# A change to a kernel

A Trainium2 kernel in raw Bass. Each change is traced through the code before it is run; then its result is given, and at the end why.

## The inputs

From the reference program:

~~~python
kernel_name = 'mk_dlrm_tower_d1_rec_r8_5dce54'
~~~

The reference program's inputs, by name, type and shape:

~~~text
dense_ctx: float32 [2048, 16]
ids: int32 [2048, 32]
tbl_0: float32 [1250, 256]
tbl_1: float32 [1000, 256]
tbl_2: float32 [1000, 256]
tbl_3: float32 [1000, 256]
tbl_4: float32 [12500, 256]
tbl_5: float32 [1250, 256]
tbl_6: float32 [1250, 256]
tbl_7: float32 [1000, 256]
tbl_8: float32 [12500, 256]
tbl_9: float32 [1000, 256]
tbl_10: float32 [1250, 256]
tbl_11: float32 [1000, 256]
tbl_12: float32 [12500, 256]
tbl_13: float32 [1000, 256]
tbl_14: float32 [1000, 256]
tbl_15: float32 [1000, 256]
tbl_16: float32 [12500, 256]
tbl_17: float32 [12500, 256]
tbl_18: float32 [1250, 256]
tbl_19: float32 [1000, 256]
tbl_20: float32 [1000, 256]
tbl_21: float32 [1000, 256]
tbl_22: float32 [12500, 256]
tbl_23: float32 [1250, 256]
tbl_24: float32 [1250, 256]
tbl_25: float32 [1000, 256]
tbl_26: float32 [1000, 256]
tbl_27: float32 [12500, 256]
tbl_28: float32 [1000, 256]
tbl_29: float32 [12500, 256]
tbl_30: float32 [1000, 256]
tbl_31: float32 [1000, 256]
W_top1: float32 [512, 512]
b_top1: float32 [512]
W_top2: float32 [512, 256]
b_top2: float32 [256]
W_top3: float32 [256, 1]
~~~

## The kernel

This version passes the check below.

~~~python
import concourse.bass as bass
from concourse import mybir
from concourse.alu_op_type import AluOpType as ALU
from contextlib import ExitStack
F32 = mybir.dt.float32
F32R = mybir.dt.float32r
I32 = mybir.dt.int32
U32 = mybir.dt.uint32
ACT = mybir.ActivationFunctionType
P = 128
B = 2048
N = 32
D = 256
C = 16
H1 = 512
H2 = 256
PAIRS = N * (N - 1) // 2
FEAT = PAIRS + C
PAIR_AT = [r * (2 * N - r - 1) // 2 for r in range(N)]
KD = D // P
KF = FEAT // P
K1 = H1 // P
K2 = H2 // P
SELECTED = (26, 28, 30, 31)
NM = len(SELECTED)
NG = N - NM
ORDER = [f for f in range(N) if f not in SELECTED] + list(SELECTED)
VM = 1000
KV = -(-VM // P)
V_LAST = VM - (KV - 1) * P
STEP = 32
FPG = P // STEP
TILES = N // FPG
STEPS = B // STEP
BANKS = 2
TPB = TILES // BANKS
BANK = [TPB, NG // FPG - TPB]
SPB = P // N
BPU = STEP // SPB // BANKS
GROUP = 512
GROUPS = B // GROUP
SPG = GROUP // STEP
BPG = GROUP // SPB
UPG = SPG * BANKS
LOT = 256
LOTS = B // LOT
SPL = LOT // STEP
ALL_ROUNDS = SPL // 2
UPL = UPG * LOT // GROUP
HOTS = KV // 2
PIECES = NM * 2
WHOLE, EARLY, LATE = (0, BPG), (0, 96), (96, 32)
FILL = {"t1": 0, "t2": 8, "l1": 12, "l2": 16, "l3": 18}
FILLS = (4, 15)
INSIDE = 100
def run_plan(t1, pairs, t2, l1, l2, l3):
    return ([("t1", n, INSIDE + t1) for n in range(8)] + [("pair", n, u) for n, u in enumerate(pairs)]
            + [("t2", n, u) for n, u in enumerate(t2)]
            + [("l1" + "ab"[h % 2], h // 2, u) for h, u in enumerate(l1)]
            + [("l2" + "ab"[h % 2], h // 2, u) for h, u in enumerate(l2)] + [("l3", 0, l3)])
DENSE_PLAN = run_plan(0, [0, 1, 1, 2, 2, 3, 3, 4], [4, 4, 6, 6], [8, 10, 12, 14, 16, 18, 20, 22],
                      [24, 26, 28, 30], 31)
FINAL_PLAN = run_plan(0, [0, 1, 1, 2, 2, 3, 3, 4], [4, 4, 6, 6], [8, 8, 10, 10, 12, 12, 14, 14],
                      [16, 16, 17, 17], 19)
EARLY_PLAN = run_plan(24, [24, 24, 24, 24, 24, 25, 25, 25], [25, 25, 26, 26],
                      [27, 27, 28, 28, 29, 29, 30, 30], [30, 30, 31, 31], 31)
SELECT_AT = [1, 3, 5, 7, 9, 11, 13, 14]
PAIRED = [8 - max(r for r in range(N) if PAIR_AT[r] <= (KF - 1 - n) * P) // 4 for n in range(KF)]
def plan_of(g):
    last = isinstance(g, int) and g == GROUPS - 1
    pieces = []
    if isinstance(g, int) and g == 0:
        pieces += [("split", f, max(0, SELECT_AT[2 * f] - 3), 1, 0) for f in range(NM)]
    else:
        pieces += [(k, n, u, g - 1, WHOLE) for k, n, u in (FINAL_PLAN if last else DENSE_PLAN)]
    if last:
        pieces += [(k, n, u, g, EARLY) for k, n, u in EARLY_PLAN]
    for half in range(1 if last else 2):
        lot = g * 2 + half + 1
        for p, at in enumerate(SELECT_AT):
            pieces.append(("sel", p, half * UPL + at, lot, half))
            pieces += [("hot", p * HOTS + c, half * UPL + at - 1, lot, half) for c in range(HOTS)]
    plan = {}
    for kind, n, unit, d, part in sorted(pieces, key=lambda x: x[0] == "hot"):
        plan.setdefault(unit, []).append((kind, n, d, part))
    return plan
def late_plan():
    steps = [(k, n) for n in range(8) for k in ("t1", "pair")]
    return steps + [(k, n) for k, n, _ in DENSE_PLAN if k not in ("t1", "pair")]
def owner(fill):
    return 0 if fill < FILL["t2"] and fill % 2 == 0 else 1
def count_of(d, fill):
    return d * FILLS[owner(fill)] + ((fill // 2 if fill < FILL["t2"] else fill - FILL["t2"] + 4) + 1)
def units_until(d, part):
    if part is WHOLE:
        return d * UPG + UPG
    return (GROUPS - 1) * UPG + (part[0] + part[1]) // BPU
def emptied(wait, done, d, fill):
    wait(done[owner(fill)], count_of(d, fill))
def dlrm_tower(nc, table, ids, base, ident, ids_m, chunk_row, ctx_rows, w1, b1, w2, b2, w3, y):
    stack = ExitStack()
    with stack:
        def sb(name, shape, dt=F32):
            return stack.enter_context(nc.sbuf_tensor(name, shape, dt))
        def ps(name, cols=512):
            return stack.enter_context(nc.psum_tensor(name, [P, cols], F32))
        def sem(name):
            return stack.enter_context(nc.semaphore(name))
        ids_sb = sb("ids_sb", [P, STEPS * TILES], I32)
        base_sb = sb("base_sb", [P, TILES])
        ident_sb = sb("ident_sb", [P, P])
        chunk_row_sb = sb("chunk_row_sb", [P, KV])
        ids_m_sb = sb("ids_m_sb", [P, 2, NM, LOT], I32)
        ctx_sb = sb("ctx_sb", [P, GROUPS, SPB, C])
        w1_sb = sb("w1_sb", [P, KF, H1])
        b1_sb = sb("b1_sb", [P, K1])
        w2_sb = sb("w2_sb", [P, K1, H2])
        b2_sb = sb("b2_sb", [P, K2])
        w3_sb = sb("w3_sb", [P, K2])
        row_at = sb("row_at", [P, 2, TILES], U32)
        rows = sb("rows", [P, 2, TILES, D])
        rows_t = sb("rows_t", [P, 2, 2, KD, STEP * N], F32R)
        tab_hi = sb("tab_hi", [P, NM, KV, D], F32R)
        tab_lo = sb("tab_lo", [P, NM, KV, D], F32R)
        hot = sb("hot", [P, HOTS, LOT], F32R)
        sel_t = sb("sel_t", [P, 2, KD, NM, LOT])
        gram = sb("gram", [P, N, BPG])
        turned_m = sb("turned_m", [P, SPB, N, N])
        flat = turned_m[:, :, :, :].rearrange("p s j i -> p (s j i)")
        h1 = flat[:, 0:K1 * GROUP].rearrange("p (k n) -> p k n", k=K1)
        h2 = flat[:, K1 * GROUP:(K1 + K2) * GROUP].rearrange("p (k n) -> p k n", k=K2)
        feat = sb("feat", [P, SPB, FEAT])
        feat_t = sb("feat_t", [P, KF, GROUP])
        tab_raw = [flat[:, 0:KV * D], flat[:, KV * D:2 * KV * D],
                   feat_t[:, :, :].rearrange("p k n -> p (k n)"),
                   sel_t[:, 0, :, :, :].rearrange("p k f s -> p (k f s)")]
        tab_raw = [t.rearrange("p (c d) -> p c d", c=KV) for t in tab_raw]
        y_sb = sb("y_sb", [1, GROUP])
        turn_ps = [ps(f"turn_ps{k}") for k in range(KD)]
        gram_ps = [ps(f"gram_ps{i}", 1024) for i in range(2)]
        four_ps = [gram_ps[i][:, j * 512:(j + 1) * 512] for i in range(2) for j in range(2)]
        dense_ps = ps("dense_ps")
        sel_ps = ps("sel_ps")[:, :].rearrange("p (k s) -> p k s", k=KD)
        ids_in, ids_rest_in, ident_in = sem("ids_in"), sem("ids_rest_in"), sem("ident_in")
        tab_in = [sem(f"tab_in{f}") for f in range(NM)]
        chunk_row_in, consts_in = sem("chunk_row_in"), sem("consts_in")
        ids_m_in = [sem(f"ids_m_in{i}") for i in range(2)]
        staged = sem("staged")
        slots_taken = sem("slots_taken")
        landed = [sem(f"landed{i}") for i in range(2 * BANKS)]
        turned = [sem(f"turned{k}") for k in range(KD)]
        kept_hi = [sem(f"kept_hi{k}") for k in range(KD)]
        kept_lo = [sem(f"kept_lo{k}") for k in range(KD)]
        multiplied = sem("multiplied")
        half_kept = sem("half_kept")
        gram_kept = sem("gram_kept")
        split_hi, split_lo = sem("split_hi"), sem("split_lo")
        hot_done = sem("hot_done")
        sel_done = sem("sel_done")
        sel_kept = sem("sel_kept")
        full = [sem(f"full{i}") for i in range(2)]
        done = [sem(f"done{i}") for i in range(2)]
        paired = sem("paired")
        stored = sem("stored")
        block = stack.enter_context(nc.Block())
        @block.sync
        def _(sp):
            early = 2 * TILES
            def load_ids_m(lot, par=None):
                par = lot % 2 if par is None else par
                sp.dma_start(ids_m_sb[:, par, :, :],
                             ids_m[:, bass.ds(lot * LOT, LOT)].partition_broadcast(P)
                             ).then_inc(ids_m_in[par], 16)
            sp.dma_start(ids_sb[:, 0:early], ids[:, 0:early]).then_inc(ids_in, 16)
            sp.dma_start(ids_sb[:, early:], ids[:, early:]).then_inc(ids_rest_in, 16)
            load_ids_m(1)
            for f in range(NM):
                first = table.shape[0] - (NM - f) * VM
                sp.dma_start(tab_raw[f][:, 0:KV - 1, :],
                             table[first:first + (KV - 1) * P, :].rearrange("(c p) d -> p c d", p=P)
                             ).then_inc(tab_in[f], 16)
                sp.dma_start(tab_raw[f][0:V_LAST, KV - 1, :], table[first + (KV - 1) * P:first + VM, :]
                             ).then_inc(tab_in[f], 16)
            load_ids_m(2)
            sp.dma_start(ctx_sb[:, :, :, :],
                         ctx_rows.rearrange("(g t) (s c) -> t g s c", t=BPG, c=C)).then_inc(consts_in, 16)
            sp.dma_start(w1_sb[:, :, :], w1.rearrange("(k p) n -> p k n", p=P)).then_inc(consts_in, 16)
            sp.dma_start(w2_sb[:, :, :], w2.rearrange("(k p) n -> p k n", p=P)).then_inc(consts_in, 16)
            sp.dma_start(b1_sb[:, :], b1).then_inc(consts_in, 16)
            sp.dma_start(b2_sb[:, :], b2).then_inc(consts_in, 16)
            sp.dma_start(w3_sb[:, :], w3).then_inc(consts_in, 16)
            with sp.Fori(1, GROUPS - 1) as g:
                for lot in range(1, 3):
                    sp.wait_ge(hot_done, g * (2 * PIECES * HOTS) + (lot - 2) * (PIECES * HOTS))
                    load_ids_m(g * 2 + lot, lot % 2)
            sp.wait_ge(hot_done, (LOTS - 3) * (PIECES * HOTS))
            load_ids_m(LOTS - 1)
        @block.gpsimd
        def _(pool):
            def gather(r, bank):
                for par in range(2):
                    for c in range(BANKS):
                        pool.wait_ge(staged, r * (2 * BANKS) + (par * BANKS + c + 1))
                        pool.sem_inc(slots_taken, 1)
                        for t in range(TPB * c, TPB * c + bank[c]):
                            nc.gpsimd.indirect_dma_start(
                                out=rows[:, par, t, :], out_offset=None, in_=table,
                                in_offset=bass.IndirectOffsetOnAxis(ap=row_at[:, par, t:t + 1], axis=0),
                            ).then_inc(landed[par * BANKS + c], 16)
            with pool.Fori(0, ALL_ROUNDS) as r:
                gather(r, [TPB] * BANKS)
            with pool.Fori(ALL_ROUNDS, STEPS // 2) as r:
                gather(r, BANK)
        @block.tensor
        def _(pe):
            def turn(par, c, rnd, n):
                tiles = bank_tiles(rnd, c)
                if tiles == BANK[c]:
                    pe.wait_ge(landed[par * BANKS + c],
                               rnd * (16 * BANK[c]) + 16 * (BANK[c] + ALL_ROUNDS * (TPB - BANK[c])))
                else:
                    pe.wait_ge(landed[par * BANKS + c], (rnd + 1) * (16 * TPB))
                for k in range(KD):
                    if not isinstance(n, int) or n > 0:
                        pe.wait_ge(kept_lo[k], n)
                    for t in range(tiles):
                        last = nc.tensor.transpose(turn_ps[k][:, t * P:(t + 1) * P],
                                                   rows[:, par, TPB * c + t, k * P:(k + 1) * P],
                                                   ident_sb[:, :])
                    last.then_inc(turned[k], 1)
            def multiply(par, c, n):
                if c == 0:
                    for k in range(KD):
                        pe.wait_ge(kept_lo[k], n + BANKS)
                if not isinstance(n, int) or n >= 2:
                    pe.wait_ge(gram_kept, n - 1)
                for b in range(BPU):
                    for k in range(KD):
                        at = (c * BPU + b) * P
                        last = nc.tensor.matmul(
                            gram_ps[c][:, b * 2 * P:(b + 1) * 2 * P].rearrange("p (h x) -> p h x", h=2),
                            rows_t[:, par, 0, k, at:at + P], rows_t[:, par, :, k, at:at + P],
                            start=(k == 0), stop=(k == KD - 1))
                last.then_inc(multiplied, 1)
            def select(piece, lot):
                f, half = divmod(piece, 2)
                pe.wait_ge(hot_done, lot * (PIECES * HOTS) + (piece + 1 - PIECES) * HOTS)
                if isinstance(lot, int) and lot == 1 and half == 0:
                    pe.wait_ge(split_lo, 2 * f + 2)
                if half == 0 and (f or not isinstance(lot, int) or lot > 1):
                    pe.wait_ge(sel_kept, lot * NM + (f - NM))
                for k in range(KD):
                    for c in range(HOTS):
                        v = half * HOTS + c
                        rows_v = V_LAST if v == KV - 1 else P
                        for tab in (tab_hi, tab_lo):
                            last = nc.tensor.matmul(
                                sel_ps[:, k, :], tab[0:rows_v, f, v, k * P:(k + 1) * P],
                                hot[0:rows_v, c, :], start=(v == 0 and k == 0 and tab is tab_hi),
                                stop=(v == KV - 1 and k == KD - 1 and tab is tab_lo))
                last.then_inc(sel_done, 1)
            def dense(kind, n, d, part):
                if kind == "pair":
                    return
                kind, half = kind[:2], kind[2:]
                fill = FILL[kind] + n
                bank = bank_for(four_ps, dense_ps, fill, part)
                end = part[0] + part[1]
                cols = SPB * part[1]
                if kind == "t1" and n == 0:
                    pe.wait_ge(gram_kept, units_until(d, part))
                if half != "b":
                    if fill > FILL["t2"] and part is not LATE:
                        emptied(pe.wait_ge, done, d, fill - 1)
                    elif fill >= 4 and (kind == "t1" or part is LATE):
                        emptied(pe.wait_ge, done, d, fill - 4)
                    elif kind == "t2" and (not isinstance(d, int) or d > 0):
                        pe.wait_ge(done[1], d * FILLS[1])
                if kind == "t1":
                    for c in range(4):
                        j = N - 4 * (n + 1) + c
                        last = nc.tensor.transpose(bank[0:end, c * P:(c + 1) * P],
                                                   gram[:, j, 0:end], ident_sb[:, :])
                elif kind == "t2":
                    pe.wait_ge(paired, d * 8 + PAIRED[n])
                    k = KF - 1 - n
                    for c in range(SPB):
                        last = nc.tensor.transpose(bank[:, c * P:c * P + end],
                                                   feat[0:end, c, k * P:(k + 1) * P],
                                                   ident_sb[0:end, 0:end])
                elif kind == "l1":
                    if half != "b":
                        emptied(pe.wait_ge, done, d, FILL["l1"] - 1)
                    for k in halves(KF, half):
                        last = nc.tensor.matmul(bank[:, 0:cols], w1_sb[:, k, n * P:(n + 1) * P],
                                                feat_t[:, k, 0:cols], start=(k == 0), stop=(k == KF - 1))
                elif kind == "l2":
                    if half != "b":
                        emptied(pe.wait_ge, done, d, FILL["l2"] - 1)
                    for k in halves(K1, half):
                        last = nc.tensor.matmul(bank[:, 0:cols], w2_sb[:, k, n * P:(n + 1) * P],
                                                h1[:, k, 0:cols], start=(k == 0), stop=(k == K1 - 1))
                else:
                    emptied(pe.wait_ge, done, d, FILL["l3"] - 1)
                    for k in range(K2):
                        last = nc.tensor.matmul(bank[0:1, 0:cols], w3_sb[:, k:k + 1],
                                                h2[:, k, 0:cols], start=(k == 0), stop=(k == K2 - 1))
                if half != "a":
                    last.then_inc(full[owner(fill)], 1)
            def group(g, plan):
                for u in range(UPG):
                    i, c = divmod(u, BANKS)
                    if not (isinstance(g, int) and g == GROUPS - 1 and i == SPG - 1):
                        turn((i + 1) % 2, c, g * (SPG // 2) + (i + 1) // 2, g * UPG + (u + BANKS))
                    for kind, n, d, part in plan.get(INSIDE + u, ()):
                        dense(kind, n, d, part)
                    for before in range(2):
                        if INSIDE + u - before in plan:
                            _, _, d, _ = plan[INSIDE + u - before][0]
                            for fill in range(4 + 2 * before, 6 + 2 * before):
                                emptied(pe.wait_ge, done, d, fill)
                    multiply(i % 2, c, g * UPG + u)
                    for kind, n, d, part in plan.get(u, ()):
                        if kind == "sel":
                            select(n, d)
                        elif kind not in ("hot", "split"):
                            dense(kind, n, d, part)
            pe.wait_ge(ident_in, 16)
            for c in range(BANKS):
                turn(0, c, 0, c)
            group(0, plan_of(0))
            pe.wait_ge(consts_in, 16 * 6)
            with pe.Fori(1, GROUPS - 1) as g:
                group(g, plan_of(g))
            group(GROUPS - 1, plan_of(GROUPS - 1))
            for kind, n in late_plan():
                dense(kind, n, GROUPS, LATE)
        @block.vector
        def _(dve):
            def keep_lo(par, c, k, tiles):
                out, src = bank_of(rows_t, turn_ps, par, c, k, 1, tiles)
                hi, _ = bank_of(rows_t, turn_ps, par, c, k, 0, tiles)
                return nc.vector.tensor_tensor(out, src, hi.bitcast(F32), ALU.subtract)
            def keep_lo_selected(par, i):
                out, src = selected_of(rows_t, sel_t, par, i, 1)
                hi, _ = selected_of(rows_t, sel_t, par, i, 0)
                return nc.vector.tensor_tensor(out, src, hi.bitcast(F32), ALU.subtract)
            def keep_turned(par, c, n, i, tiles):
                for k in range(KD):
                    dve.wait_ge(kept_hi[k], n + 1)
                    if k == KD - 1 and tiles < TPB:
                        keep_lo_selected(par, i)
                    keep_lo(par, c, k, tiles).then_inc(kept_lo[k], 1)
            def stage(par, c, step):
                nc.vector.tensor_tensor(row_at[:, par, TPB * c:TPB * (c + 1)],
                                        ids_sb[:, bass.ds(step * TILES + TPB * c, TPB)],
                                        base_sb[:, TPB * c:TPB * (c + 1)], ALU.add).then_inc(staged, 1)
            def keep_gram(c, n, first_block):
                dve.wait_ge(half_kept, n + 1)
                for s in range(SPB):
                    place, _, hi_lo = own_of(gram, gram_ps, c, s, first_block)
                    last = nc.vector.tensor_tensor(place, hi_lo, place, ALU.add)
                last.then_inc(gram_kept, 1)
            def build_hot(chunk, lot, par):
                f, v = divmod(chunk, KV)
                c = v % HOTS
                if chunk == 0:
                    dve.wait_ge(ids_m_in[par], lot * 8 + par * 8)
                if c == 0 and (not isinstance(lot, int) or lot > 1 or chunk):
                    dve.wait_ge(sel_done, lot * PIECES + (chunk // HOTS - PIECES))
                nc.vector.tensor_scalar(hot[:, c, :], ids_m_sb[:, par, f, :],
                                        chunk_row_sb[:, v:v + 1], None, ALU.is_equal).then_inc(hot_done, 1)
            def split(f):
                for v, (chunks, valid) in enumerate(((slice(0, KV - 1), P), (slice(KV - 1, KV), V_LAST))):
                    dve.wait_ge(split_hi, 2 * f + v + 1)
                    nc.vector.tensor_tensor(
                        tab_lo[0:valid, f, chunks, :], tab_raw[f][0:valid, chunks, :],
                        tab_hi[0:valid, f, chunks, :].bitcast(F32), ALU.subtract).then_inc(split_lo, 1)
            def dense(kind, n, d, part, g):
                blocks = slice(part[0], part[0] + part[1])
                if kind == "pair":
                    for fill in range(max(0, n - 1), n + 1):
                        emptied(dve.wait_ge, done, d, fill)
                    for r in range(N - 4 * (n + 1), N - 4 * n):
                        if r < N - 1:
                            last = nc.vector.tensor_tensor(
                                feat[blocks, :, PAIR_AT[r]:PAIR_AT[r] + N - 1 - r],
                                turned_m[blocks, :, r, r + 1:N], turned_m[blocks, :, r + 1:N, r], ALU.add)
                    last.then_inc(paired, 1)
                    return
                fill = FILL[kind[:2]] + n
                if owner(fill) != 0:
                    return
                dve.wait_ge(full[0], count_of(d, fill))
                if n == 0:
                    nc.vector.tensor_copy(feat[blocks, :, PAIRS:FEAT], ctx_sb[blocks, g, :, :])
                nc.vector.tensor_copy(*columns_of(turned_m, bank_for(four_ps, dense_ps, fill, part), n,
                                                  blocks)).then_inc(done[0], 1)
            def group(g, plan):
                last_group = isinstance(g, int) and g == GROUPS - 1
                for u in range(UPG):
                    i, c = divmod(u, BANKS)
                    if not (last_group and i == SPG - 1):
                        keep_turned((i + 1) % 2, c, g * UPG + (u + BANKS), (i + 1) % SPG,
                                    step_tiles(g, i + 1, c))
                    if not (last_group and i + 3 >= SPG):
                        stage((i + 1) % 2, c, g * SPG + (i + 3))
                    for kind, n, d, part in plan.get(INSIDE + u, ()):
                        dense(kind, n, d, part, d if part is WHOLE else GROUPS - 1)
                    keep_gram(c, g * UPG + u, u * BPU)
                    for kind, n, d, part in plan.get(u, ()):
                        if kind == "hot":
                            build_hot(n, d, (part + 1) % 2)
                        elif kind == "split":
                            split(n)
                        elif kind != "sel":
                            dense(kind, n, d, part, d if part is WHOLE else GROUPS - 1)
            dve.wait_ge(ids_in, 32)
            for par in range(2):
                nc.vector.tensor_tensor(row_at[:, par, :], ids_sb[:, par * TILES:(par + 1) * TILES],
                                        base_sb[:, :], ALU.add).then_inc(staged, BANKS)
            dve.wait_ge(ids_rest_in, 16)
            for c in range(BANKS):
                keep_turned(0, c, c, 0, TPB)
                stage(0, c, 2)
            dve.wait_ge(chunk_row_in, 16)
            dve.wait_ge(consts_in, 16 * 6)
            group(0, plan_of(0))
            with dve.Fori(1, GROUPS - 1) as g:
                group(g, plan_of(g))
            group(GROUPS - 1, plan_of(GROUPS - 1))
            for kind, n in late_plan():
                dense(kind, n, GROUPS, LATE, GROUPS - 1)
        @block.scalar
        def _(act):
            def keep_turned(par, c, n, i, tiles, lot=None):
                for k in range(KD):
                    act.wait_ge(turned[k], n + 1)
                    if k == KD - 1 and tiles < TPB:
                        if i % SPL == 0:
                            act.wait_ge(sel_kept, lot * NM)
                        nc.scalar.copy(*selected_of(rows_t, sel_t, par, i, 0))
                    nc.scalar.copy(*bank_of(rows_t, turn_ps, par, c, k, 0, tiles)).then_inc(kept_hi[k], 1)
            def keep_half(c, n, first_block):
                act.wait_ge(multiplied, n + 1)
                for s in range(SPB):
                    place, hi_hi, _ = own_of(gram, gram_ps, c, s, first_block)
                    last = nc.scalar.activation(place, hi_hi, ACT.Copy, scale=0.5)
                last.then_inc(half_kept, 1)
            def keep_selected(f, lot, par):
                act.wait_ge(sel_done, lot * PIECES + (2 * (f + 1) - PIECES))
                for k in range(KD):
                    last = nc.scalar.copy(sel_t[:, par, k, f, :], sel_ps[:, k, :])
                last.then_inc(sel_kept, 1)
            def split(f):
                act.wait_ge(tab_in[f], 32)
                for chunks, valid in ((slice(0, KV - 1), P), (slice(KV - 1, KV), V_LAST)):
                    nc.scalar.copy(tab_hi[0:valid, f, chunks, :], tab_raw[f][0:valid, chunks, :]
                                   ).then_inc(split_hi, 1)
            def dense(kind, n, d, part, g):
                kind, half = kind[:2], kind[2:]
                fill = FILL.get(kind, 0) + n
                if kind == "pa" or half == "a" or owner(fill) != 1:
                    return
                bank = bank_for(four_ps, dense_ps, fill, part)
                cols = SPB * part[1]
                blocks = slice(part[0], part[0] + part[1])
                act.wait_ge(full[1], count_of(d, fill))
                if kind == "t1":
                    last = nc.scalar.copy(*columns_of(turned_m, bank, n, blocks))
                elif kind == "t2":
                    last = nc.scalar.copy(*features_of(feat_t, bank, n, blocks, cols))
                elif kind == "l1":
                    last = nc.scalar.activation(h1[:, n, 0:cols], bank[:, 0:cols], ACT.Relu,
                                                bias=b1_sb[:, n:n + 1])
                elif kind == "l2":
                    last = nc.scalar.activation(h2[:, n, 0:cols], bank[:, 0:cols], ACT.Relu,
                                                bias=b2_sb[:, n:n + 1])
                else:
                    if not isinstance(d, int) or d > 0:
                        act.wait_ge(stored, d * 16)
                    last = nc.scalar.copy(y_sb[0:1, 0:cols].rearrange("p (b s) -> p s b", s=SPB),
                                          bank[0:1, 0:cols].rearrange("p (s b) -> p s b", s=SPB))
                last.then_inc(done[1], 1)
                if kind == "l3":
                    emptied(act.wait_ge, done, d, fill)
                    act.dma_start(y[:, bass.ds(g * GROUP + part[0] * SPB, cols)],
                                  y_sb[:, 0:cols]).then_inc(stored, 16)
            def group(g, plan):
                for u in range(UPG):
                    i, c = divmod(u, BANKS)
                    if not (isinstance(g, int) and g == GROUPS - 1 and i == SPG - 1):
                        keep_turned((i + 1) % 2, c, g * UPG + (u + BANKS), (i + 1) % SPG,
                                    step_tiles(g, i + 1, c), g * 2 + (i + 1) // SPL)
                    for kind, n, d, part in plan.get(INSIDE + u, ()):
                        dense(kind, n, d, part, d if part is WHOLE else GROUPS - 1)
                    keep_half(c, g * UPG + u, u * BPU)
                    for kind, n, d, part in plan.get(u, ()):
                        if kind == "sel":
                            if n % 2:
                                keep_selected(n // 2, d, (part + 1) % 2)
                        elif kind == "split":
                            split(n)
                        elif kind != "hot":
                            dense(kind, n, d, part, d if part is WHOLE else GROUPS - 1)
            act.dma_start(base_sb[:, :], base).then_inc(ids_in, 16)
            act.dma_start(ident_sb[:, :], ident).then_inc(ident_in, 16)
            act.dma_start(chunk_row_sb[:, :], chunk_row).then_inc(chunk_row_in, 16)
            for c in range(BANKS):
                keep_turned(0, c, c, 0, TPB)
            act.wait_ge(consts_in, 16 * 6)
            group(0, plan_of(0))
            with act.Fori(1, GROUPS - 1) as g:
                group(g, plan_of(g))
            group(GROUPS - 1, plan_of(GROUPS - 1))
            for kind, n in late_plan():
                dense(kind, n, GROUPS, LATE, GROUPS - 1)
            act.wait_ge(stored, 16 * (GROUPS + 1))
def halves(count, half):
    return {"": range(count), "a": range(count // 2), "b": range(count // 2, count)}[half]
def bank_tiles(rnd, c):
    return TPB if isinstance(rnd, int) and rnd < ALL_ROUNDS else BANK[c]
def step_tiles(g, i, c):
    return bank_tiles(i // 2 if isinstance(g, int) and g == 0 else ALL_ROUNDS, c)
def bank_for(four_ps, dense_ps, fill, part):
    return four_ps[fill % 4] if fill < FILL["t2"] or part is LATE else dense_ps
def own_of(gram, gram_ps, c, s, first_block):
    at = slice(s * N, (s + 1) * N)
    own = gram_ps[c][at, :].rearrange("p (b h x) -> p b h x", b=BPU, h=2)
    return (gram[at, :, first_block:first_block + BPU].rearrange("p j b -> p b j"),
            own[:, :, 0, at], own[:, :, 1, at])
def bank_of(rows_t, turn_ps, par, c, k, lo, tiles):
    f0 = c * TPB * FPG
    return (rows_t[:, par, lo, k, :].rearrange("p (s f) -> p f s", f=N)[:, f0:f0 + tiles * FPG, :],
            turn_ps[k][:, 0:tiles * P].rearrange("p (f s) -> p f s", s=STEP))
def selected_of(rows_t, sel_t, par, i, lo):
    lot, step = divmod(i, SPL)
    return (rows_t[:, par, lo, :, :].rearrange("p k (s f) -> p k f s", f=N)[:, :, NG:N, :],
            sel_t[:, lot, :, :, step * STEP:(step + 1) * STEP])
def columns_of(turned_m, bank, n, blocks):
    j0 = N - 4 * (n + 1)
    return (turned_m[blocks, :, j0:j0 + 4, :],
            bank[blocks, :].rearrange("p (j s i) -> p s j i", j=4, s=SPB))
def features_of(feat_t, bank, n, blocks, cols):
    return (feat_t[:, KF - 1 - n, 0:cols].rearrange("p (s b) -> p s b", s=SPB),
            bank[:, :].rearrange("p (s b) -> p s b", s=SPB)[:, :, blocks])
def kernel(dense_ctx, ids, W_top1, b_top1, W_top2, b_top2, W_top3, **tables):
    import numpy as np
    import concourse.bacc as bacc
    from concourse.bass_utils import run_bass_kernel_spmd
    parts = [np.asarray(tables[f"tbl_{f}"]) for f in ORDER]
    first = np.cumsum([0] + [t.shape[0] for t in parts[:N - 1]])
    ids = np.asarray(ids)[:, ORDER]
    pairs = [sorted((ORDER[i], ORDER[j])) for i in range(N) for j in range(i + 1, N)]
    w1_rows = [PAIR_AT[i] + j - i - 1 for i, j in pairs] + list(range(PAIRS, FEAT))
    arrays = {
        "table": np.concatenate(parts, axis=0),
        "ids": np.ascontiguousarray(ids.reshape(STEPS, STEP, TILES, FPG)
                                    .transpose(3, 1, 0, 2).reshape(P, STEPS * TILES)),
        "base": np.repeat(first.reshape(TILES, FPG).T, STEP, axis=0).astype(np.float32),
        "ident": np.eye(P, dtype=np.float32),
        "ids_m": np.ascontiguousarray(ids[:, NG:].T),
        "chunk_row": (np.arange(KV)[None, :] * P + np.arange(P)[:, None]).astype(np.float32),
        "ctx_rows": np.asarray(dense_ctx).reshape(B // SPB, SPB * C),
        "w1": np.asarray(W_top1)[w1_rows],
        "b1": np.ascontiguousarray(np.asarray(b_top1).reshape(K1, P).T),
        "w2": np.asarray(W_top2),
        "b2": np.ascontiguousarray(np.asarray(b_top2).reshape(K2, P).T),
        "w3": np.ascontiguousarray(np.asarray(W_top3).reshape(K2, P).T),
    }
    nc = bacc.Bacc("TRN2", target_bir_lowering=False, num_devices=1)
    args = [nc.dram_tensor(n, a.shape, mybir.dt.from_np(a.dtype), kind="ExternalInput").ap()
            for n, a in arrays.items()]
    y = nc.dram_tensor("y", (1, B), F32, kind="ExternalOutput").ap()
    dlrm_tower(nc, *args, y)
    result = run_bass_kernel_spmd(nc, [arrays], core_ids=[0])
    return result.results[0]["y"].reshape(B, 1)
~~~

## The check

Each version is built for the chip and then run in the instruction-level simulator with its race detector on. The run must end, and the outputs must be finite and agree with the reference within bounds. A version can fail by a data race, a semaphore race, a deadlock, NaN or inf, wrong values, a read of memory that it has not written, or a refusal by the build. The simulator fills memory that was never written with NaN and refuses most reads of bytes that still belong to an earlier tile.

## Change 1, to the kernel above

~~~diff
--- before.py
+++ after.py
@@ -45,11 +45,14 @@
 LOT = 256
 LOTS = B // LOT
 SPL = LOT // STEP
-ALL_ROUNDS = SPL // 2
+ROUNDS = STEPS // 2
+RPL = SPL // 2
 UPL = UPG * LOT // GROUP
 HOTS = KV // 2
 PIECES = NM * 2
-WHOLE, EARLY, LATE = (0, BPG), (0, 96), (96, 32)
+WHOLE, EARLY, LATE = (0, BPG), ((0, 64), (64, 32)), (96, 32)
+RUNS = GROUPS + len(EARLY)
+MIN_TURN = 72
 FILL = {"t1": 0, "t2": 8, "l1": 12, "l2": 16, "l3": 18}
 FILLS = (4, 15)
 INSIDE = 100
@@ -58,12 +61,15 @@
             + [("t2", n, u) for n, u in enumerate(t2)]
             + [("l1" + "ab"[h % 2], h // 2, u) for h, u in enumerate(l1)]
             + [("l2" + "ab"[h % 2], h // 2, u) for h, u in enumerate(l2)] + [("l3", 0, l3)])
-DENSE_PLAN = run_plan(0, [0, 1, 1, 2, 2, 3, 3, 4], [4, 4, 6, 6], [8, 10, 12, 14, 16, 18, 20, 22],
+DENSE_PLAN = run_plan(0, [0, 1, 1, 2, 3, 4, 5, 6], [4, 5, 6, 7], [8, 10, 12, 14, 16, 18, 20, 22],
                       [24, 26, 28, 30], 31)
-FINAL_PLAN = run_plan(0, [0, 1, 1, 2, 2, 3, 3, 4], [4, 4, 6, 6], [8, 8, 10, 10, 12, 12, 14, 14],
-                      [16, 16, 17, 17], 19)
-EARLY_PLAN = run_plan(24, [24, 24, 24, 24, 24, 25, 25, 25], [25, 25, 26, 26],
-                      [27, 27, 28, 28, 29, 29, 30, 30], [30, 30, 31, 31], 31)
+FINAL_PLAN = run_plan(0, [0, 1, 1, 2, 2, 3, 4, 5], [4, 5, 6, 7], [8, 8, 9, 10, 10, 11, 12, 12],
+                      [13, 14, 14, 15], 16)
+EARLY_AT = (18, 25)
+EARLY_PLAN = (run_plan(EARLY_AT[0], [18, 18, 18, 19, 19, 19, 20, 20], [20, 20, 21, 21],
+                       [21, 21, 22, 22, 22, 22, 23, 23], [23, 23, 24, 24], 24),
+              run_plan(EARLY_AT[1], [25, 25, 25, 26, 26, 26, 27, 27], [27, 27, 28, 28],
+                       [28, 28, 29, 29, 29, 29, 30, 30], [30, 30, 31, 31], 31))
 SELECT_AT = [1, 3, 5, 7, 9, 11, 13, 14]
 PAIRED = [8 - max(r for r in range(N) if PAIR_AT[r] <= (KF - 1 - n) * P) // 4 for n in range(KF)]
 def plan_of(g):
@@ -74,19 +80,22 @@
     else:
         pieces += [(k, n, u, g - 1, WHOLE) for k, n, u in (FINAL_PLAN if last else DENSE_PLAN)]
     if last:
-        pieces += [(k, n, u, g, EARLY) for k, n, u in EARLY_PLAN]
-    for half in range(1 if last else 2):
+        for r, (part, steps) in enumerate(zip(EARLY, EARLY_PLAN)):
+            pieces += [(k, n, u, g + r, part) for k, n, u in steps]
+    for half in range(0 if last else 2):
         lot = g * 2 + half + 1
         for p, at in enumerate(SELECT_AT):
             pieces.append(("sel", p, half * UPL + at, lot, half))
             pieces += [("hot", p * HOTS + c, half * UPL + at - 1, lot, half) for c in range(HOTS)]
     plan = {}
-    for kind, n, unit, d, part in sorted(pieces, key=lambda x: x[0] == "hot"):
+    for kind, n, unit, d, part in sorted(pieces, key=lambda x: x[0] not in ("split", "hot")):
         plan.setdefault(unit, []).append((kind, n, d, part))
     return plan
 def late_plan():
     steps = [(k, n) for n in range(8) for k in ("t1", "pair")]
     return steps + [(k, n) for k, n, _ in DENSE_PLAN if k not in ("t1", "pair")]
+def turned_blocks(part):
+    return max(part[0] + part[1], MIN_TURN)
 def owner(fill):
     return 0 if fill < FILL["t2"] and fill % 2 == 0 else 1
 def count_of(d, fill):
@@ -94,7 +103,11 @@
 def units_until(d, part):
     if part is WHOLE:
         return d * UPG + UPG
-    return (GROUPS - 1) * UPG + (part[0] + part[1]) // BPU
+    return (GROUPS - 1) * UPG + dict(zip(EARLY, EARLY_AT)).get(part, UPG)
+def owner(fill):
+    return 0 if fill < FILL["t2"] and fill % 2 == 0 else 1
+def count_of(d, fill):
+    return d * FILLS[owner(fill)] + ((fill // 2 if fill < FILL["t2"] else fill - FILL["t2"] + 4) + 1)
 def emptied(wait, done, d, fill):
     wait(done[owner(fill)], count_of(d, fill))
 def dlrm_tower(nc, table, ids, base, ident, ids_m, chunk_row, ctx_rows, w1, b1, w2, b2, w3, y):
@@ -139,8 +152,8 @@
         turn_ps = [ps(f"turn_ps{k}") for k in range(KD)]
         gram_ps = [ps(f"gram_ps{i}", 1024) for i in range(2)]
         four_ps = [gram_ps[i][:, j * 512:(j + 1) * 512] for i in range(2) for j in range(2)]
-        dense_ps = ps("dense_ps")
-        sel_ps = ps("sel_ps")[:, :].rearrange("p (k s) -> p k s", k=KD)
+        two_ps = [ps("dense_ps"), ps("sel_ps")]
+        sel_ps = two_ps[1][:, :].rearrange("p (k s) -> p k s", k=KD)
         ids_in, ids_rest_in, ident_in = sem("ids_in"), sem("ids_rest_in"), sem("ident_in")
         tab_in = [sem(f"tab_in{f}") for f in range(NM)]
         chunk_row_in, consts_in = sem("chunk_row_in"), sem("consts_in")
@@ -174,6 +187,8 @@
             sp.dma_start(ids_sb[:, 0:early], ids[:, 0:early]).then_inc(ids_in, 16)
             sp.dma_start(ids_sb[:, early:], ids[:, early:]).then_inc(ids_rest_in, 16)
             load_ids_m(1)
+            sp.wait_ge(ident_in, 16)
+            sp.wait_ge(ids_rest_in, 16)
             for f in range(NM):
                 first = table.shape[0] - (NM - f) * VM
                 sp.dma_start(tab_raw[f][:, 0:KV - 1, :],
@@ -193,8 +208,6 @@
                 for lot in range(1, 3):
                     sp.wait_ge(hot_done, g * (2 * PIECES * HOTS) + (lot - 2) * (PIECES * HOTS))
                     load_ids_m(g * 2 + lot, lot % 2)
-            sp.wait_ge(hot_done, (LOTS - 3) * (PIECES * HOTS))
-            load_ids_m(LOTS - 1)
         @block.gpsimd
         def _(pool):
             def gather(r, bank):
@@ -207,19 +220,17 @@
                                 out=rows[:, par, t, :], out_offset=None, in_=table,
                                 in_offset=bass.IndirectOffsetOnAxis(ap=row_at[:, par, t:t + 1], axis=0),
                             ).then_inc(landed[par * BANKS + c], 16)
-            with pool.Fori(0, ALL_ROUNDS) as r:
+            with pool.Fori(0, RPL) as r:
                 gather(r, [TPB] * BANKS)
-            with pool.Fori(ALL_ROUNDS, STEPS // 2) as r:
+            with pool.Fori(RPL, ROUNDS - RPL) as r:
                 gather(r, BANK)
+            with pool.Fori(ROUNDS - RPL, ROUNDS) as r:
+                gather(r, [TPB] * BANKS)
         @block.tensor
         def _(pe):
             def turn(par, c, rnd, n):
                 tiles = bank_tiles(rnd, c)
-                if tiles == BANK[c]:
-                    pe.wait_ge(landed[par * BANKS + c],
-                               rnd * (16 * BANK[c]) + 16 * (BANK[c] + ALL_ROUNDS * (TPB - BANK[c])))
-                else:
-                    pe.wait_ge(landed[par * BANKS + c], (rnd + 1) * (16 * TPB))
+                pe.wait_ge(landed[par * BANKS + c], gathers_until(rnd, c) * 16)
                 for k in range(KD):
                     if not isinstance(n, int) or n > 0:
                         pe.wait_ge(kept_lo[k], n)
@@ -264,23 +275,26 @@
                     return
                 kind, half = kind[:2], kind[2:]
                 fill = FILL[kind] + n
-                bank = bank_for(four_ps, dense_ps, fill, part)
+                bank = bank_for(four_ps, two_ps, fill, part)
                 end = part[0] + part[1]
                 cols = SPB * part[1]
                 if kind == "t1" and n == 0:
                     pe.wait_ge(gram_kept, units_until(d, part))
                 if half != "b":
-                    if fill > FILL["t2"] and part is not LATE:
-                        emptied(pe.wait_ge, done, d, fill - 1)
-                    elif fill >= 4 and (kind == "t1" or part is LATE):
-                        emptied(pe.wait_ge, done, d, fill - 4)
-                    elif kind == "t2" and (not isinstance(d, int) or d > 0):
+                    banks = 1 if part is WHOLE else 2
+                    if kind == "t1" or part is LATE:
+                        if fill >= 4:
+                            emptied(pe.wait_ge, done, d, fill - 4)
+                    elif fill >= FILL["t2"] + banks:
+                        emptied(pe.wait_ge, done, d, fill - banks)
+                    elif not isinstance(d, int) or d > 0:
                         pe.wait_ge(done[1], d * FILLS[1])
                 if kind == "t1":
+                    rows_up = turned_blocks(part)
                     for c in range(4):
                         j = N - 4 * (n + 1) + c
-                        last = nc.tensor.transpose(bank[0:end, c * P:(c + 1) * P],
-                                                   gram[:, j, 0:end], ident_sb[:, :])
+                        last = nc.tensor.transpose(bank[0:rows_up, c * P:(c + 1) * P],
+                                                   gram[:, j, 0:rows_up], ident_sb[:, :])
                 elif kind == "t2":
                     pe.wait_ge(paired, d * 8 + PAIRED[n])
                     k = KF - 1 - n
@@ -317,7 +331,7 @@
                     for before in range(2):
                         if INSIDE + u - before in plan:
                             _, _, d, _ = plan[INSIDE + u - before][0]
-                            for fill in range(4 + 2 * before, 6 + 2 * before):
+                            for fill in range(4 + 2 * c, 6 + 2 * c):
                                 emptied(pe.wait_ge, done, d, fill)
                     multiply(i % 2, c, g * UPG + u)
                     for kind, n, d, part in plan.get(u, ()):
@@ -334,7 +348,7 @@
                 group(g, plan_of(g))
             group(GROUPS - 1, plan_of(GROUPS - 1))
             for kind, n in late_plan():
-                dense(kind, n, GROUPS, LATE)
+                dense(kind, n, RUNS - 1, LATE)
         @block.vector
         def _(dve):
             def keep_lo(par, c, k, tiles):
@@ -394,7 +408,7 @@
                 dve.wait_ge(full[0], count_of(d, fill))
                 if n == 0:
                     nc.vector.tensor_copy(feat[blocks, :, PAIRS:FEAT], ctx_sb[blocks, g, :, :])
-                nc.vector.tensor_copy(*columns_of(turned_m, bank_for(four_ps, dense_ps, fill, part), n,
+                nc.vector.tensor_copy(*columns_of(turned_m, bank_for(four_ps, two_ps, fill, part), n,
                                                   blocks)).then_inc(done[0], 1)
             def group(g, plan):
                 last_group = isinstance(g, int) and g == GROUPS - 1
@@ -424,13 +438,13 @@
                 keep_turned(0, c, c, 0, TPB)
                 stage(0, c, 2)
             dve.wait_ge(chunk_row_in, 16)
+            group(0, plan_of(0))
             dve.wait_ge(consts_in, 16 * 6)
-            group(0, plan_of(0))
             with dve.Fori(1, GROUPS - 1) as g:
                 group(g, plan_of(g))
             group(GROUPS - 1, plan_of(GROUPS - 1))
             for kind, n in late_plan():
-                dense(kind, n, GROUPS, LATE, GROUPS - 1)
+                dense(kind, n, RUNS - 1, LATE, GROUPS - 1)
         @block.scalar
         def _(act):
             def keep_turned(par, c, n, i, tiles, lot=None):
@@ -462,7 +476,7 @@
                 fill = FILL.get(kind, 0) + n
                 if kind == "pa" or half == "a" or owner(fill) != 1:
                     return
-                bank = bank_for(four_ps, dense_ps, fill, part)
+                bank = bank_for(four_ps, two_ps, fill, part)
                 cols = SPB * part[1]
                 blocks = slice(part[0], part[0] + part[1])
                 act.wait_ge(full[1], count_of(d, fill))
@@ -508,22 +522,30 @@
             act.dma_start(chunk_row_sb[:, :], chunk_row).then_inc(chunk_row_in, 16)
             for c in range(BANKS):
                 keep_turned(0, c, c, 0, TPB)
+            group(0, plan_of(0))
             act.wait_ge(consts_in, 16 * 6)
-            group(0, plan_of(0))
             with act.Fori(1, GROUPS - 1) as g:
                 group(g, plan_of(g))
             group(GROUPS - 1, plan_of(GROUPS - 1))
             for kind, n in late_plan():
-                dense(kind, n, GROUPS, LATE, GROUPS - 1)
-            act.wait_ge(stored, 16 * (GROUPS + 1))
+                dense(kind, n, RUNS - 1, LATE, GROUPS - 1)
+            act.wait_ge(stored, 16 * RUNS)
 def halves(count, half):
     return {"": range(count), "a": range(count // 2), "b": range(count // 2, count)}[half]
 def bank_tiles(rnd, c):
-    return TPB if isinstance(rnd, int) and rnd < ALL_ROUNDS else BANK[c]
+    return TPB if isinstance(rnd, int) and not RPL <= rnd < ROUNDS - RPL else BANK[c]
 def step_tiles(g, i, c):
-    return bank_tiles(i // 2 if isinstance(g, int) and g == 0 else ALL_ROUNDS, c)
-def bank_for(four_ps, dense_ps, fill, part):
-    return four_ps[fill % 4] if fill < FILL["t2"] or part is LATE else dense_ps
+    return bank_tiles(g * (SPG // 2) + i // 2, c) if isinstance(g, int) else BANK[c]
+def gathers_until(rnd, c):
+    if isinstance(rnd, int) and rnd < RPL:
+        return (rnd + 1) * TPB
+    if isinstance(rnd, int) and rnd >= ROUNDS - RPL:
+        return (rnd + 1 - (ROUNDS - 2 * RPL)) * TPB + (ROUNDS - 2 * RPL) * BANK[c]
+    return rnd * BANK[c] + (BANK[c] + RPL * (TPB - BANK[c]))
+def bank_for(four_ps, two_ps, fill, part):
+    if fill < FILL["t2"] or part is LATE:
+        return four_ps[fill % 4]
+    return two_ps[0 if part is WHOLE else fill % 2]
 def own_of(gram, gram_ps, c, s, first_block):
     at = slice(s * N, (s + 1) * N)
     own = gram_ps[c][at, :].rearrange("p (b h x) -> p b h x", b=BPU, h=2)
~~~

### Trace

1. Hunks in order:
   - Constants: `ROUNDS=32`, `RPL=4`; `EARLY` becomes two parts; `RUNS=6`, `MIN_TURN=72`; new DENSE, FINAL and EARLY unit lists.
   - `plan_of`: two early runs (d = 3, 4), no `sel`/`hot` in the last group, split and hot sorted first.
   - `turned_blocks`, `units_until`, and repeated definitions of `owner` and `count_of`.
   - `two_ps` = dense bank and sel bank.
   - sync: two waits before the table loads; the load of lot 7 is removed.
   - gpsimd: three gather loops.
   - tensor: `gathers_until`, new bank waits, 72-row transposes, `4 + 2 * c`, `RUNS - 1`.
   - vector and scalar: `consts_in` wait moved after `group(0)`; `stored` total of 16*6.
   - Helpers: `bank_tiles`, `step_tiles`, `gathers_until`, `bank_for`.

2. Gathers. STEPS=64, so there are 32 rounds; TPB=4, BANK=[4,3]. Pool gathers 4+4 tiles in rounds 0-3 and 28-31, and 4+3 between. For c=1, `gathers_until` gives 16 at round 3, 4*3+3+4=19 at round 4 (16+3), and (29-24)*4+72=92 at round 28 (16+72+4). Round 31 gives 104 = 16+72+16. In the dynamic loop, rnd runs from 8 to 24, always middle. The counts agree.

3. Do the engines agree on the tile count? PE uses rnd = g*8+(i+1)//2; DVE and ACT use `bank_tiles(g * (SPG // 2) + i // 2, c)` with i+1 passed in, the same number. In group 3, steps 8-15 are rounds 28-31, with 4 tiles. Tile 7 is then gathered, turned and kept whole, so lot 7 needs no selection. Lot 6 (steps 0-7 of group 3) comes from `sel_t[:, 0]`, which group 2's half 1 writes: par (1+1)%2=0. ACT waits `sel_kept` at 6*4=24, which is six lots of four. Closed.

4. Removed lot 7. Lots 1-6 remain: loads 1, 2, then 3, 4, 5, 6 from the loop. `ids_m_in[1]` reaches 16, 32, 48 for lots 1, 3, 5, and the waits `lot*8+par*8` give the same. No remaining wait counts lot 7: `hot_done` and `sel_done` end at lot 6, and the sync loop waits only up to 128 of 192.

5. Could hot-first ordering deadlock? At unit 13 DVE issues hot 7, which waits for piece 6. PE selects piece 6 at unit 13 with hot 6 from unit 12 and has no dense work there. At unit 4, hot 2 waits for piece 1, selected at PE unit 3, before any t2. At unit 6, hot 3 waits for piece 2 at PE unit 5, behind t2 1, which needs six pairs; pair 5 is at DVE unit 4. Pair 7, behind hot 3, is needed by t2 3 at unit 7. There is no cycle. Splits fall at units 0, 2, 6, 10; selects of those features at 1, 5, 9, 13.

6. Pair counts. PAIRED = [4, 6, 7, 8]. DENSE: four pairs by unit 2 for t2 at 4; six by 4 for 5; seven by 5 for 6; eight by 6 for 7. FINAL: eight by unit 5 for t2 at 7. EARLY 0: four by 19, six by 19, eight by 20, for t2 at 20, 20, 21, 21. EARLY 1 is the same shifted by seven. All hold.

7. Run numbers. Whole runs are d=0, 1, 2; early 3, 4; late 5. `count_of` counts 4 and 15 per run without a gap; `stored` ends at 96. Outputs start at 1536, 1792 and 1920 with 256, 128 and 128 columns, covering group 3.

8. Is gram ready for early runs? `units_until` gives 96+18 and 96+25. Four blocks per unit means 72 and 100 blocks kept; transposes read 72 and 96. So `MIN_TURN` reads only written columns. The unit-18 writes begin at block 72. DVE copies rows 0:64, then 64:96, inside the rows transposed.

9. Does the second run, starting at odd unit 25, collide in PSUM? `multiply` with c=1 writes `gram_ps[1]`, which holds fills 2, 3, 6, 7. The new `range(4 + 2 * c, 6 + 2 * c)` waits for 6, 7 at unit 25 and 4, 5 at unit 26. At units 18, 19 it gives 4, 5 then 6, 7. Before fill 0 the `gram_kept` wait has emptied both gram tensors. This closes the bank question; the old form would not have suited 25.

10. sel bank reuse. Early fills 8, 10, 12... use dense, odd ones sel. Fills 8 and 9 wait `done[1] >= d*15`; at d=3 that follows all FINAL fills on ACT, and ACT's last read of `sel_ps` (group 2, unit 30) is earlier on that queue. The Trainium skill describes ScalarE's queue as strict FIFO, and PE also waits on ACT-derived `kept_lo` counts in between. From fill 10 the wait is `fill - 2`, the same bank. l1 a and b halves stay adjacent in one bank with no other fill in it; matmul groups open with `start`.

11. turned_m aliases h1 and h2. FINAL l3 is at PE unit 16, early t1 at 18; early l3 at 24, the next t1 at 25. DVE and ACT write turned_m only after `full`, incremented by later PE transposes, and the Trainium skill says matmuls complete in program order. h1 is written after t2 3, which waited for all eight pairs. feat_t rewrites follow the previous l1 the same way.

12. t2 with 64 rows: `feat[0:64]` against `ident_sb[0:64, 0:64]` is a 64-row operand starting at partition 0. The skill warns about different row tiles in one bank; a fill's four transposes share one tile, and the previous user of the bank was waited out by `done`. For the second run, end=96 reads feat 0:64 left by the first run, which is written; only columns 64:96 are copied out. Partition starts 0, 64, 96 are multiples of 32.

13. Moved consts wait. Group 0 has no dense pieces, so no read of ctx, b1, b2 or w. DVE still waits `chunk_row_in` and `ids_in` at 32 before its reads. The sync waits on `ident_in` and `ids_rest_in` are met by DMAs already issued without dependence on sync's later work. No old name (`ALL_ROUNDS`, `dense_ps`) remains used.

14. Late run: t1 waits `gram_kept` 128, and fills from 4 wait `fill - 4` on four banks. Fills 0-3 land in banks whose gram data is kept. h1 and feat_t from run 4 are finished on PE.

15. No fault was found. The riskiest access is the early run's use of the sel bank and gram banks; `pe.wait_ge(done[1], d * FILLS[1])` and the `4 + 2 * c` waits close it. What stays open is the 64-row transpose shape in the builder. The forecast is a pass.

Verdict before the run: it passes the check (chance of passing: 85 in 100).

### Result

The version passed the check.

## Why change 1 passed

A near version failed with a data race:

~~~text
PsumBankConflict: PSUM bank conflict (core 0): PE WRITE(gram_ps0) and the earlier DVE READ(gram_ps0) both use PSUM bank 2, partitions 0-31, and nothing orders them: the earlier instruction is DVE instruction #1244 and engine PE is only synchronized with DVE instructions through #1242.
Prior Instruction I-5324 : DVE TensorTensor wait:S[half_kept]>=121 out=[dt.float32@gram_set+96:[[4096, 32], [1, 4], [128, 32]]] in=[dt.float32@gram_ps0_set+128:[[1024, 32], [256, 4], [1, 32]], dt.float32@gram_set+96:[[4096, 32], [1, 4], [128, 32]]] op=AluOpType.add 
[cut]
~~~

From that version to this one:

~~~diff
--- before.py
+++ after.py
@@ -66,7 +66,8 @@
 FINAL_PLAN = run_plan(0, [0, 1, 1, 2, 2, 3, 4, 5], [4, 5, 6, 7], [8, 8, 9, 10, 10, 11, 12, 12],
                       [13, 14, 14, 15], 16)
-EARLY_PLAN = (run_plan(18, [18, 18, 18, 19, 19, 19, 20, 20], [20, 20, 21, 21],
+EARLY_AT = (18, 25)
+EARLY_PLAN = (run_plan(EARLY_AT[0], [18, 18, 18, 19, 19, 19, 20, 20], [20, 20, 21, 21],
                        [21, 21, 22, 22, 22, 22, 23, 23], [23, 23, 24, 24], 24),
-              run_plan(25, [25, 25, 25, 26, 26, 26, 27, 27], [27, 27, 28, 28],
+              run_plan(EARLY_AT[1], [25, 25, 25, 26, 26, 26, 27, 27], [27, 27, 28, 28],
                        [28, 28, 29, 29, 29, 29, 30, 30], [30, 30, 31, 31], 31))
 SELECT_AT = [1, 3, 5, 7, 9, 11, 13, 14]
@@ -103,5 +104,9 @@
     if part is WHOLE:
         return d * UPG + UPG
-    return (GROUPS - 1) * UPG + turned_blocks(part) // BPU
+    return (GROUPS - 1) * UPG + dict(zip(EARLY, EARLY_AT)).get(part, UPG)
+def owner(fill):
+    return 0 if fill < FILL["t2"] and fill % 2 == 0 else 1
+def count_of(d, fill):
+    return d * FILLS[owner(fill)] + ((fill // 2 if fill < FILL["t2"] else fill - FILL["t2"] + 4) + 1)
 def emptied(wait, done, d, fill):
     wait(done[owner(fill)], count_of(d, fill))
@@ -327,5 +332,5 @@
                         if INSIDE + u - before in plan:
                             _, _, d, _ = plan[INSIDE + u - before][0]
-                            for fill in range(4 + 2 * before, 6 + 2 * before):
+                            for fill in range(4 + 2 * c, 6 + 2 * c):
                                 emptied(pe.wait_ge, done, d, fill)
                     multiply(i % 2, c, g * UPG + u)
@@ -434,6 +439,6 @@
                 stage(0, c, 2)
             dve.wait_ge(chunk_row_in, 16)
+            group(0, plan_of(0))
             dve.wait_ge(consts_in, 16 * 6)
-            group(0, plan_of(0))
             with dve.Fori(1, GROUPS - 1) as g:
                 group(g, plan_of(g))
@@ -518,6 +523,6 @@
             for c in range(BANKS):
                 keep_turned(0, c, c, 0, TPB)
+            group(0, plan_of(0))
             act.wait_ge(consts_in, 16 * 6)
-            group(0, plan_of(0))
             with act.Fori(1, GROUPS - 1) as g:
                 group(g, plan_of(g))
~~~

The easiest place to break is the second early run. Its first-stage transposes go at unit `EARLY_AT[1]` = 25 and write `four_ps`, the banks of `gram_ps`. By then PE has issued `multiply` for units 0 to 24 of the last group, so DVE must have finished unit 24, which is `gram_kept` 96 + 25 = 121. `dict(zip(EARLY, EARLY_AT)).get(part, UPG)` gives exactly that.

The near version used `turned_blocks(part) // BPU`: 96 // 4 = 24, so the wait was 120. That covers the 96 gram columns the transposes read, but not the banks they overwrite. The message agrees: the unordered DVE read waits `half_kept` >= 121, which is n = 120, and its output starts at column 96 = 24 * 4, so it is `keep_gram` of unit 24 reading `gram_ps0`. For the first run both forms give 18 (72 // 4).

The message decides the case; the PSUM page also says that two engines in one bank and quadrant collide.

After the transposes, unit 25 multiplies into `gram_ps[1]`, so fills 6 and 7 must be emptied first. `range(4 + 2 * c, 6 + 2 * c)` waits for them; the near form waited for 4 and 5 there, likely a second race (not run).

The trace in hindsight. The forecast was right. Steps 8 and 9 decided it: step 8 formed 96+25, and step 9 saw that "the `gram_kept` wait has emptied both gram tensors", which is the bank reason and not only the data reason. Step 9 also found that unit 25 needs fills 6 and 7. Recounted: 25 units times 4 blocks is 100 blocks, the wait is 121, gathers are 19, 92 and 104, and stores reach 96. The last step names the `4 + 2 * c` waits and the `done[1]` wait, but not the 121 wait that the near version lacked. The result settles the doubt over the 64-row transpose for the build and simulator; nothing was run on a chip.

To carry over. When a run that reuses accumulator banks is moved to another unit, count its start wait from the units already multiplied into those banks, not from the columns it reads, and recheck which bank the next multiply writes when the unit is odd.
